# A change to a kernel

A Trainium2 kernel in raw Bass. Each change is traced through the code before it is run; then its result is given, and at the end why.

## The kernel

This version passes the check below.

~~~python
from contextlib import ExitStack
import concourse.bass as bass
from concourse import mybir
F32 = mybir.dt.float32
I32 = mybir.dt.int32
ALU = mybir.AluOpType
ACT = mybir.ActivationFunctionType
P = 128
FIELDS = 32
QUADS = P // FIELDS
BATCH = 512
DIM = 256
CHUNKS = DIM // P
GROUPS = BATCH // QUADS
PAIRS = GROUPS // 2
RING = 16
OCTET = 8
OCTETS = GROUPS // OCTET
OCTET_PAIRS = OCTET // 2
OCTET_COLS = OCTET * QUADS
BLOCK = 128
BLOCKS = BATCH // BLOCK
BLOCK_PAIRS = BLOCK // QUADS // 2
SLOTS = FIELDS // QUADS
H1 = 512
H2 = 256
N1 = H1 // P
N2 = H2 // P
DENSE = 16
U8 = mybir.dt.uint8
ROW_BYTES = DIM * 4
SP_GROUPS = (43, 84)
ACT_GROUPS = (64, 112)
SHARED_GROUP = 121
SHARED_BY_SP = 112
SINGLE_GROUPS = SP_GROUPS + (SHARED_GROUP,) + ACT_GROUPS
SP_ROWS = P * len(SP_GROUPS) + SHARED_BY_SP
ACT_ROWS = P * len(SINGLE_GROUPS) - SP_ROWS
LOAD = 32
ACT_ROWS_A_PAIR = 5
GATHERED = tuple(g for g in range(GROUPS) if g not in SINGLE_GROUPS)
IDLE_PASSES = 17
DOT_SHARE = ((0, 3), (3, 6), (6, 8), (8, 8))
def tower_kernel(nc, ids, single_ids, tables, dense, w1, w2, vectors, y):
    with ExitStack() as ctx:
        def sb(name, shape, dt=F32):
            return ctx.enter_context(nc.sbuf_tensor(name, shape, dt))
        def psum(name, shape):
            return ctx.enter_context(nc.psum_tensor(name, shape, F32))
        def sem(name):
            return ctx.enter_context(nc.semaphore(name))
        ids_sb = sb("ids_sb", [P, GROUPS + 1], I32)
        idx = sb("idx", [P, GROUPS], I32)
        ident = sb("ident", [P, P])
        rows = sb("rows", [P, RING, DIM])
        single_sb = sb("single_sb", [1, 2, SP_ROWS + ACT_ROWS], I32)
        row_at = sb("row_at", [1, SP_ROWS + ACT_ROWS], I32)
        single_rows = sb("single_rows", [P, len(SINGLE_GROUPS), DIM])
        xt = sb("xt", [P, 2, 2, DIM])
        z = sb("z", [P, SLOTS, BATCH])
        w1_sb = sb("w1_sb", [P, SLOTS, H1])
        w2_sb = sb("w2_sb", [P, N1, H2])
        vec_sb = sb("vec_sb", [P, N1 + 2 * N2])
        h1 = sb("h1", [P, N1, BLOCK])
        h2 = sb("h2", [P, N2, BLOCK])
        y_row = sb("y_row", [1, BATCH])
        single_u8 = single_rows[:].bitcast(U8)
        tables_u8 = tables.rearrange("r d -> (r d)").bitcast(U8)
        b1 = vec_sb[:, 0:N1]
        b2 = vec_sb[:, N1:N1 + N2]
        w3 = vec_sb[:, N1 + N2:N1 + 2 * N2]
        xt_ps = psum("xt_ps", [P, 2, 2, DIM])
        gram_ps = psum("gram_ps", [P, 2, OCTET, P])
        act_ps = psum("act_ps", [P, 4, BLOCK])
        dve_ps = psum("dve_ps", [P, 4, BLOCK])
        h1_ps = [act_ps[:, 0, :], dve_ps[:, 0, :], act_ps[:, 1, :], dve_ps[:, 1, :]]
        h2_ps = [act_ps[:, 2, :], dve_ps[:, 2, :]]
        y_ps = dve_ps[0:1, 3, :]
        ids_loaded = sem("ids_loaded")
        single_loaded = sem("single_loaded")
        dense_loaded = sem("dense_loaded")
        w1_loaded = sem("w1_loaded")
        w2_loaded = sem("w2_loaded")
        vec_loaded = sem("vec_loaded")
        idx_ready = sem("idx_ready")
        row_summed = sem("row_summed")
        row_at_ready = sem("row_at_ready")
        ident_zeroed = sem("ident_zeroed")
        ident_ready = sem("ident_ready")
        rows_landed = [sem(f"rows_landed_{n}") for n in range(RING)]
        single_landed = [sem(f"single_landed_{n}") for n in range(len(SINGLE_GROUPS))]
        transposed = sem("transposed")
        xt_ready = sem("xt_ready")
        xt_act = sem("xt_act")
        gram_done = sem("gram_done")
        z_dve = sem("z_dve")
        z_act = sem("z_act")
        h1_done = sem("h1_done")
        h1_act = sem("h1_act")
        h1_dve = sem("h1_dve")
        h2_done = sem("h2_done")
        h2_act = sem("h2_act")
        h2_dve = sem("h2_dve")
        y_done = sem("y_done")
        y_copied = sem("y_copied")
        y_stored = sem("y_stored")
        z_by_quad = z[:].rearrange("p s (g q) -> p q g s", q=QUADS)
        def copy_dots(copy, quads, first, count, part=(0, 8)):
            o, at = first // OCTET, first % OCTET
            pieces = [(q, jq) for q in quads for jq in range(QUADS)][part[0]:part[1]]
            for q, jq in pieces:
                lo = 1 if jq == 0 else 0
                j0 = FIELDS * q + SLOTS * jq
                last = copy(
                    z_by_quad[FIELDS * jq:FIELDS * (jq + 1), q, first:first + count, lo:SLOTS],
                    gram_ps[FIELDS * q:FIELDS * (q + 1), o % 2, at:at + count, j0 + lo:j0 + SLOTS])
            return last
        def fetch_rows(engine, kind, lo, hi):
            _, starts = nc.values_load_multi_w_load_instructions(
                row_at[:, lo:hi], engines=[kind], min_val=0, max_val=(tables.shape[0] - 1) * ROW_BYTES,
                skip_runtime_bounds_check_because="each DMA checks its own address against the table's end")
            for n, start in enumerate(starts):
                group, p = divmod(lo + n, P)
                yield engine.dma_start(single_u8[p:p + 1, group, :], tables_u8[bass.ds(start, ROW_BYTES)]
                                       ).then_inc(single_landed[group], 16)
        def stage_of(pair, delay):
            b, at = divmod(pair - delay - OCTET_PAIRS + 1, BLOCK_PAIRS)
            return b - 1 if at == 0 and 1 <= b < BLOCKS else None
        block = ctx.enter_context(nc.Block())
        @block.sync
        def _(sp):
            sp.dma_start(ids_sb[:], ids).then_inc(ids_loaded, 16)
            sp.wait_ge(row_at_ready, 1)
            for lo in range(0, SP_ROWS, LOAD):
                for _ in fetch_rows(sp, mybir.EngineType.SP, lo, min(lo + LOAD, SP_ROWS)):
                    pass
            sp.wait_ge(y_copied, BLOCKS)
            sp.dma_start(y.rearrange("b o -> o b"), y_row[:]).then_inc(y_stored, 16)
            sp.wait_ge(y_stored, 16)
        @block.gpsimd
        def _(pool):
            nc.gpsimd.memset(ident[:], 0.0).then_inc(ident_zeroed, 1)
            pool.wait_ge(ident_zeroed, 1)
            nc.gpsimd.affine_select(out=ident[:], in_=ident[:], compare_op=ALU.not_equal, fill=1.0,
                                    base=0, pattern=[[-1, P]], channel_multiplier=1).then_inc(ident_ready, 1)
            pool.wait_ge(idx_ready, 1)
            for n, g in enumerate(GATHERED):
                if n == RING:
                    pool.wait_ge(idx_ready, 2)
                if n >= RING:
                    pool.wait_ge(transposed, GATHERED[n - RING] + 1)
                pool.indirect_dma_start(rows[:, n % RING, :], None, tables,
                                        bass.IndirectOffsetOnAxis(idx[:, g:g + 1], 0)
                                        ).then_inc(rows_landed[n % RING], 16)
        @block.tensor
        def _(pe):
            def transpose_group(g, bank, place):
                if g in SINGLE_GROUPS:
                    n = SINGLE_GROUPS.index(g)
                    x = single_rows[:, n, :]
                    pe.wait_ge(single_landed[n], 16 * P)
                else:
                    n = GATHERED.index(g)
                    x = rows[:, n % RING, :]
                    pe.wait_ge(rows_landed[n % RING], 16 * (n // RING + 1))
                for k in range(CHUNKS):
                    last = nc.tensor.transpose(xt_ps[:, bank, place, P * k:P * (k + 1)],
                                               x[:, P * k:P * (k + 1)], ident[:])
                last.then_inc(transposed, 1)
            def gram_group(g, bank, place):
                for k in range(CHUNKS):
                    x = xt[:, bank, place, P * k:P * (k + 1)]
                    last = nc.tensor.matmul(gram_ps[:, g // OCTET % 2, g % OCTET, :], x, x,
                                            start=(k == 0), stop=(k == CHUNKS - 1))
                return last
            def transpose_pair(pair):
                for place in range(2):
                    transpose_group(2 * pair + place, pair % 2, place)
            def gram_pair(pair):
                octet = pair // OCTET_PAIRS
                if pair % OCTET_PAIRS == 0 and octet >= 2:
                    pe.wait_ge(z_dve, octet - 1)
                    pe.wait_ge(z_act, octet - 1)
                pe.wait_ge(xt_ready, pair + 1)
                gram_group(2 * pair, pair % 2, 0)
                gram_group(2 * pair + 1, pair % 2, 1).then_inc(gram_done, 1)
            def h1_part(b, m):
                if m == 0 and b:
                    pe.wait_ge(h2_act, b)
                elif m == 1 and b:
                    pe.wait_ge(y_copied, b)
                elif m >= 2:
                    pe.wait_ge(h1_dve if m % 2 else h1_act, 2 * b + 1)
                for s in range(SLOTS):
                    last = nc.tensor.matmul(h1_ps[m], w1_sb[:, s, P * m:P * (m + 1)],
                                            z[:, s, BLOCK * b:BLOCK * (b + 1)],
                                            start=(s == 0), stop=(s == SLOTS - 1))
                last.then_inc(h1_done, 1)
            def h1_first(b):
                octets = (b + 1) * BLOCK_PAIRS // OCTET_PAIRS
                pe.wait_ge(z_dve, octets)
                pe.wait_ge(z_act, octets)
                if b == 0:
                    pe.wait_ge(dense_loaded, 16)
                    pe.wait_ge(w1_loaded, 16 * SLOTS)
                h1_part(b, 0)
            def h2_all(b):
                if b == 0:
                    pe.wait_ge(w2_loaded, 16)
                pe.wait_ge(h1_act, 2 * b + 2)
                for m in range(N2):
                    for k in range(N1):
                        if m == 0 and k == N1 - 1:
                            pe.wait_ge(h1_dve, 2 * b + 2)
                        last = nc.tensor.matmul(h2_ps[m], w2_sb[:, k, P * m:P * (m + 1)],
                                                h1[:, k, :], start=(k == 0), stop=(k == N1 - 1))
                    last.then_inc(h2_done, 1)
            def y_all(b):
                if b == 0:
                    pe.wait_ge(vec_loaded, 16)
                pe.wait_ge(h2_dve, b + 1)
                for m in reversed(range(N2)):
                    if m == 0:
                        pe.wait_ge(h2_act, b + 1)
                    last = nc.tensor.matmul(y_ps, w3[:, m:m + 1], h2[:, m, :],
                                            start=(m == N2 - 1), stop=(m == 0))
                last.then_inc(y_done, 1)
            def mlp_at(pair):
                for stage, delay in ((h1_first, 0), (lambda b: h1_part(b, 1), 1), (lambda b: h1_part(b, 2), 2),
                                     (lambda b: h1_part(b, 3), 3), (h2_all, 5), (y_all, 6)):
                    b = stage_of(pair, delay)
                    if b is not None:
                        stage(b)
            pe.wait_ge(ident_ready, 1)
            transpose_pair(0)
            for pair in range(1, PAIRS - 1):
                transpose_pair(pair)
                gram_pair(pair - 1)
                mlp_at(pair)
            transpose_group(GROUPS - 2, 1, 0)
            gram_pair(PAIRS - 2)
            transpose_group(GROUPS - 1, 0, 0)
            pe.wait_ge(xt_ready, PAIRS)
            gram_group(GROUPS - 2, 1, 0)
            pe.wait_ge(xt_act, 1)
            gram_group(GROUPS - 1, 0, 0).then_inc(gram_done, 1)
            for _ in range(IDLE_PASSES):
                nc.tensor.transpose(xt_ps[:, 1, 0, 0:P], ident[:], ident[:])
            b = BLOCKS - 1
            h1_first(b)
            for m in range(1, N1):
                h1_part(b, m)
            h2_all(b)
            y_all(b)
        @block.vector
        def _(dve):
            dve.wait_ge(ids_loaded, 16)
            for lo, hi in ((0, RING + 1), (RING + 1, GROUPS)):
                nc.vector.tensor_tensor(idx[:, lo:hi], ids_sb[:, lo:hi],
                                        ids_sb[:, GROUPS:GROUPS + 1].to_broadcast([P, hi - lo]),
                                        ALU.add).then_inc(idx_ready, 1)
            dve.wait_ge(single_loaded, 16)
            nc.vector.tensor_tensor(row_at[:], single_sb[:, 0, :], single_sb[:, 1, :],
                                    ALU.add).then_inc(row_summed, 1)
            dve.wait_ge(row_summed, 1)
            nc.vector.tensor_scalar(row_at[:], row_at[:], ROW_BYTES, None, ALU.mult).then_inc(row_at_ready, 1)
            def copy_pair(pair):
                dve.wait_ge(transposed, 2 * pair + 2)
                nc.vector.tensor_copy(xt[:, pair % 2], xt_ps[:, pair % 2]).then_inc(xt_ready, 1)
            def dots(first, count, part):
                dve.wait_ge(gram_done, (first + count) // 2)
                return copy_dots(nc.vector.tensor_copy, (0, 1), first, count, part)
            def h1_relu(b, m):
                dve.wait_ge(h1_done, N1 * b + m + 1)
                nc.vector.tensor_scalar(h1[:, m, :], h1_ps[m], b1[:, m:m + 1], 0.0,
                                        ALU.add, ALU.max).then_inc(h1_dve, 1)
            def h2_relu(b):
                dve.wait_ge(h2_done, N2 * b + 2)
                nc.vector.tensor_scalar(h2[:, 1, :], h2_ps[1], b2[:, 1:2], 0.0,
                                        ALU.add, ALU.max).then_inc(h2_dve, 1)
            def y_copy(b):
                dve.wait_ge(y_done, b + 1)
                nc.vector.tensor_copy(y_row[:, BLOCK * b:BLOCK * (b + 1)], y_ps).then_inc(y_copied, 1)
            def mlp_at(pair):
                for stage, delay in ((lambda b: h1_relu(b, 1), 2), (lambda b: h1_relu(b, 3), 4),
                                     (h2_relu, 6), (y_copy, 7)):
                    b = stage_of(pair, delay)
                    if b is not None:
                        stage(b)
            for pair in range(PAIRS - 1):
                copy_pair(pair)
                if pair == 2:
                    dve.wait_ge(vec_loaded, 16)
                octet, at = divmod(pair - 1, OCTET_PAIRS)
                if octet >= 1 and DOT_SHARE[at][0] < DOT_SHARE[at][1]:
                    last = dots(OCTET * (octet - 1), OCTET, DOT_SHARE[at])
                    if DOT_SHARE[at][1] == 8:
                        last.then_inc(z_dve, 1)
                mlp_at(pair)
            dots(GROUPS - 2 * OCTET, OCTET, DOT_SHARE[2]).then_inc(z_dve, 1)
            octet = GROUPS - OCTET
            dots(octet, OCTET // 2, (0, 4))
            dve.wait_ge(transposed, GROUPS - 1)
            nc.vector.tensor_copy(xt[:, 1, 0], xt_ps[:, 1, 0]).then_inc(xt_ready, 1)
            dots(octet, OCTET // 2, (4, 8))
            dots(octet + OCTET // 2, OCTET // 2, (0, 8)).then_inc(z_dve, 1)
            b = BLOCKS - 1
            h1_relu(b, 1)
            h1_relu(b, 3)
            h2_relu(b)
            y_copy(b)
        @block.scalar
        def _(act):
            act.dma_start(single_sb[:], single_ids).then_inc(single_loaded, 16)
            act.dma_start(vec_sb[:], vectors).then_inc(vec_loaded, 16)
            act.dma_start(z[0:FIELDS, 0, :], dense).then_inc(dense_loaded, 16)
            def load_weights(pair):
                if pair < SLOTS:
                    act.wait_ge(transposed, 2 * pair + 2)
                    act.dma_start(w1_sb[:, pair, :], w1[:, pair, :]).then_inc(w1_loaded, 16)
                elif pair == SLOTS:
                    act.dma_start(w2_sb[:], w2.rearrange("(k p) n -> p k n", p=P)).then_inc(w2_loaded, 16)
            def all_rows():
                act.wait_ge(row_at_ready, 1)
                for lo in range(SP_ROWS, SP_ROWS + ACT_ROWS, LOAD):
                    yield from fetch_rows(act, mybir.EngineType.Activation, lo,
                                          min(lo + LOAD, SP_ROWS + ACT_ROWS))
            rows_left = all_rows()
            def some_rows(count):
                for _ in range(count):
                    next(rows_left, None)
            def dots(first, count, part):
                act.wait_ge(gram_done, (first + count) // 2)
                return copy_dots(nc.scalar.copy, (2, 3), first, count, part)
            def h1_relu(b, m):
                act.wait_ge(h1_done, N1 * b + m + 1)
                nc.scalar.activation(h1[:, m, :], h1_ps[m], ACT.Relu, bias=b1[:, m:m + 1]).then_inc(h1_act, 1)
            def h2_relu(b):
                act.wait_ge(h2_done, N2 * b + 1)
                nc.scalar.activation(h2[:, 0, :], h2_ps[0], ACT.Relu, bias=b2[:, 0:1]).then_inc(h2_act, 1)
            def mlp_at(pair):
                for stage, delay in ((lambda b: h1_relu(b, 0), 1), (lambda b: h1_relu(b, 2), 3), (h2_relu, 6)):
                    b = stage_of(pair, delay)
                    if b is not None:
                        stage(b)
            for pair in range(PAIRS - 1):
                load_weights(pair)
                if pair == 2:
                    act.wait_ge(vec_loaded, 16)
                octet, at = divmod(pair - 1, OCTET_PAIRS)
                if octet >= 1 and DOT_SHARE[at][0] < DOT_SHARE[at][1]:
                    last = dots(OCTET * (octet - 1), OCTET, DOT_SHARE[at])
                    if DOT_SHARE[at][1] == 8:
                        last.then_inc(z_act, 1)
                mlp_at(pair)
                some_rows(ACT_ROWS_A_PAIR)
            dots(GROUPS - 2 * OCTET, OCTET, DOT_SHARE[2]).then_inc(z_act, 1)
            octet = GROUPS - OCTET
            dots(octet, OCTET // 2, (0, 4))
            act.wait_ge(transposed, GROUPS)
            nc.scalar.copy(xt[:, 0, 0], xt_ps[:, 0, 0]).then_inc(xt_act, 1)
            dots(octet, OCTET // 2, (4, 8))
            dots(octet + OCTET // 2, OCTET // 2, (0, 8)).then_inc(z_act, 1)
            b = BLOCKS - 1
            h1_relu(b, 0)
            h1_relu(b, 2)
            h2_relu(b)
def interaction_weights(w_top1):
    import numpy as np
    out = np.zeros((QUADS, FIELDS, SLOTS, w_top1.shape[1]), w_top1.dtype)
    i, j = np.triu_indices(FIELDS, k=1)
    out[j // SLOTS, i, j % SLOTS] = w_top1[:len(i)]
    out[0, :DENSE, 0] = w_top1[len(i):]
    return out.reshape(P, SLOTS, -1)
def kernel(**inputs):
    import numpy as np
    import concourse.bacc as bacc
    from concourse.bass_utils import run_bass_kernel_spmd
    a = {name: np.asarray(x) for name, x in inputs.items()}
    tables = [a[f"tbl_{f}"] for f in range(FIELDS)]
    starts = np.cumsum([0] + [len(t) for t in tables[:-1]]).astype(np.int32)
    ids = a["ids"].reshape(GROUPS, QUADS, FIELDS).transpose(1, 2, 0).reshape(P, GROUPS)
    dense = np.zeros((FIELDS, BATCH), a["dense_ctx"].dtype)
    dense[:DENSE] = a["dense_ctx"].T
    arrays = {
        "ids": np.concatenate([ids, np.tile(starts, QUADS).reshape(P, 1)], axis=1),
        "single_ids": np.stack([ids[:, list(SINGLE_GROUPS)].T.reshape(-1),
                                np.tile(starts, QUADS * len(SINGLE_GROUPS))])[None],
        "tables": np.concatenate(tables, axis=0),
        "dense": dense,
        "w1": interaction_weights(a["W_top1"]),
        "w2": np.ascontiguousarray(a["W_top2"]),
        "vectors": np.ascontiguousarray(np.concatenate(
            [a[n].reshape(-1, P) for n in ("b_top1", "b_top2", "W_top3")], axis=0).T),
    }
    nc = bacc.Bacc("TRN2", target_bir_lowering=False, num_devices=1)
    args = [nc.dram_tensor(name, x.shape, mybir.dt.from_np(x.dtype), kind="ExternalInput").ap()
            for name, x in arrays.items()]
    y = nc.dram_tensor("y", (BATCH, 1), F32, kind="ExternalOutput").ap()
    tower_kernel(nc, *args, y)
    run = run_bass_kernel_spmd(nc, [arrays], core_ids=[0])
    return run.results[0]["y"]
~~~

## The check

Each version is built for the chip and then run in the instruction-level simulator with its race detector on. The run must end, and the outputs must be finite and agree with the reference within bounds. A version can fail by a data race, a semaphore race, a deadlock, NaN or inf, wrong values, a read of memory that it has not written, or a refusal by the build. The simulator fills memory that was never written with NaN and refuses most reads of bytes that still belong to an earlier tile.

## Change 1, to the kernel above

~~~diff
--- before.py
+++ after.py
@@ -3,6 +3,7 @@
 from concourse import mybir
 F32 = mybir.dt.float32
 I32 = mybir.dt.int32
+U8 = mybir.dt.uint8
 ALU = mybir.AluOpType
 ACT = mybir.ActivationFunctionType
 P = 128
@@ -12,36 +13,49 @@
 DIM = 256
 CHUNKS = DIM // P
 GROUPS = BATCH // QUADS
-PAIRS = GROUPS // 2
-RING = 16
-OCTET = 8
-OCTETS = GROUPS // OCTET
-OCTET_PAIRS = OCTET // 2
-OCTET_COLS = OCTET * QUADS
-BLOCK = 128
-BLOCKS = BATCH // BLOCK
-BLOCK_PAIRS = BLOCK // QUADS // 2
 SLOTS = FIELDS // QUADS
 H1 = 512
 H2 = 256
 N1 = H1 // P
 N2 = H2 // P
 DENSE = 16
-U8 = mybir.dt.uint8
 ROW_BYTES = DIM * 4
-SP_GROUPS = (43, 84)
-ACT_GROUPS = (64, 112)
-SHARED_GROUP = 121
-SHARED_BY_SP = 112
-SINGLE_GROUPS = SP_GROUPS + (SHARED_GROUP,) + ACT_GROUPS
-SP_ROWS = P * len(SP_GROUPS) + SHARED_BY_SP
-ACT_ROWS = P * len(SINGLE_GROUPS) - SP_ROWS
+LOOKED_UP = FIELDS - 1
+HOT_CHUNKS = 8
+BLOCK = 128
+BLOCKS = BATCH // BLOCK
+BLOCK_GROUPS = BLOCK // QUADS
+BLOCK_FETCHES = BLOCK_GROUPS - 1
+FETCHES = BLOCKS * BLOCK_FETCHES
+OWN = QUADS * LOOKED_UP
+PAIRS = FETCHES // 2
+RING = 16
+OCTET = 8
+SINGLE = (43, 84, 119)
+SP_ROWS = 352
+ACT_ROWS = P * len(SINGLE) - SP_ROWS
+ACT_ROW_PAIRS = range(20, 36)
 LOAD = 32
-ACT_ROWS_A_PAIR = 5
-GATHERED = tuple(g for g in range(GROUPS) if g not in SINGLE_GROUPS)
+GATHERED = tuple(n for n in range(FETCHES) if n not in SINGLE)
 IDLE_PASSES = 17
-DOT_SHARE = ((0, 3), (3, 6), (6, 8), (8, 8))
-def tower_kernel(nc, ids, single_ids, tables, dense, w1, w2, vectors, y):
+def group_of(fetch):
+    return fetch + fetch // BLOCK_FETCHES
+def groups_by(pair):
+    fetches = 2 * pair + 2
+    return fetches + fetches // BLOCK_FETCHES
+def dots_by_pair():
+    at = {}
+    for octet in range(GROUPS // OCTET - 1):
+        first = next(pair for pair in range(PAIRS + 2) if groups_by(pair - 2) >= OCTET * (octet + 1))
+        for n, part in enumerate(((0, 3), (3, 6), (6, 8))):
+            at.setdefault(first + n, []).append((octet, part))
+    return at
+DOTS_AT = dots_by_pair()
+BLOCK_READY = {b: 1 + max(pair for pair, work in DOTS_AT.items()
+                          for octet, _ in work if octet == (b + 1) * BLOCK_GROUPS // OCTET - 1)
+               for b in range(BLOCKS - 1)}
+def tower_kernel(nc, ids, single_ids, hot_ids, hot_table, tables, dense, w1, w2, vectors, y):
+    hot_rows = hot_table.shape[0] // HOT_CHUNKS
     with ExitStack() as ctx:
         def sb(name, shape, dt=F32):
             return ctx.enter_context(nc.sbuf_tensor(name, shape, dt))
@@ -49,14 +63,21 @@
             return ctx.enter_context(nc.psum_tensor(name, shape, F32))
         def sem(name):
             return ctx.enter_context(nc.semaphore(name))
-        ids_sb = sb("ids_sb", [P, GROUPS + 1], I32)
-        idx = sb("idx", [P, GROUPS], I32)
+        ids_sb = sb("ids_sb", [P, 2, FETCHES], I32)
+        idx = sb("idx", [P, FETCHES], I32)
         ident = sb("ident", [P, P])
         rows = sb("rows", [P, RING, DIM])
         single_sb = sb("single_sb", [1, 2, SP_ROWS + ACT_ROWS], I32)
         row_at = sb("row_at", [1, SP_ROWS + ACT_ROWS], I32)
-        single_rows = sb("single_rows", [P, len(SINGLE_GROUPS), DIM])
-        xt = sb("xt", [P, 2, 2, DIM])
+        single_rows = sb("single_rows", [P, len(SINGLE), DIM])
+        hot_ids_sb = sb("hot_ids_sb", [P, BATCH], I32)
+        hot_number_i = sb("hot_number_i", [P, HOT_CHUNKS], I32)
+        hot_number = sb("hot_number", [P, HOT_CHUNKS])
+        hot_sb = sb("hot_sb", [P, HOT_CHUNKS, DIM])
+        mask = sb("mask", [P, HOT_CHUNKS, BATCH])
+        hot_xt = sb("hot_xt", [P, CHUNKS, BATCH])
+        xt = sb("xt", [P, 2, 2, CHUNKS, QUADS, FIELDS])
+        last_xt = sb("last_xt", [P, 2, CHUNKS, QUADS, FIELDS])
         z = sb("z", [P, SLOTS, BATCH])
         w1_sb = sb("w1_sb", [P, SLOTS, H1])
         w2_sb = sb("w2_sb", [P, N1, H2])
@@ -69,15 +90,18 @@
         b1 = vec_sb[:, 0:N1]
         b2 = vec_sb[:, N1:N1 + N2]
         w3 = vec_sb[:, N1 + N2:N1 + 2 * N2]
-        xt_ps = psum("xt_ps", [P, 2, 2, DIM])
+        xt_ps = psum("xt_ps", [P, 2, 2, CHUNKS, P])
         gram_ps = psum("gram_ps", [P, 2, OCTET, P])
         act_ps = psum("act_ps", [P, 4, BLOCK])
         dve_ps = psum("dve_ps", [P, 4, BLOCK])
         h1_ps = [act_ps[:, 0, :], dve_ps[:, 0, :], act_ps[:, 1, :], dve_ps[:, 1, :]]
         h2_ps = [act_ps[:, 2, :], dve_ps[:, 2, :]]
         y_ps = dve_ps[0:1, 3, :]
+        hot_ps = [act_ps[:].rearrange("p a b -> p (a b)"), dve_ps[:].rearrange("p a b -> p (a b)")]
         ids_loaded = sem("ids_loaded")
         single_loaded = sem("single_loaded")
+        hot_ids_loaded = sem("hot_ids_loaded")
+        hot_loaded = [sem(f"hot_loaded_{n}") for n in range(2)]
         dense_loaded = sem("dense_loaded")
         w1_loaded = sem("w1_loaded")
         w2_loaded = sem("w2_loaded")
@@ -87,11 +111,19 @@
         row_at_ready = sem("row_at_ready")
         ident_zeroed = sem("ident_zeroed")
         ident_ready = sem("ident_ready")
+        numbered = sem("numbered")
+        number_ready = sem("number_ready")
+        mask_ready = sem("mask_ready")
+        looked_up = sem("looked_up")
+        hot_dve = sem("hot_dve")
+        hot_act = sem("hot_act")
         rows_landed = [sem(f"rows_landed_{n}") for n in range(RING)]
-        single_landed = [sem(f"single_landed_{n}") for n in range(len(SINGLE_GROUPS))]
+        single_landed = [sem(f"single_landed_{n}") for n in range(len(SINGLE))]
         transposed = sem("transposed")
         xt_ready = sem("xt_ready")
         xt_act = sem("xt_act")
+        hot_placed = sem("hot_placed")
+        hot_placed_last = sem("hot_placed_last")
         gram_done = sem("gram_done")
         z_dve = sem("z_dve")
         z_act = sem("z_act")
@@ -105,7 +137,7 @@
         y_copied = sem("y_copied")
         y_stored = sem("y_stored")
         z_by_quad = z[:].rearrange("p s (g q) -> p q g s", q=QUADS)
-        def copy_dots(copy, quads, first, count, part=(0, 8)):
+        def copy_dots(copy, quads, first, count, part):
             o, at = first // OCTET, first % OCTET
             pieces = [(q, jq) for q in quads for jq in range(QUADS)][part[0]:part[1]]
             for q, jq in pieces:
@@ -115,21 +147,31 @@
                     z_by_quad[FIELDS * jq:FIELDS * (jq + 1), q, first:first + count, lo:SLOTS],
                     gram_ps[FIELDS * q:FIELDS * (q + 1), o % 2, at:at + count, j0 + lo:j0 + SLOTS])
             return last
+        def copy_own(copy, bank, places):
+            return copy(
+                xt[:, bank, places].rearrange("p l k q f -> p (l k) q f")[:, :, :, 0:LOOKED_UP],
+                xt_ps[:, bank, places, :, 0:OWN].rearrange("p l k (q f) -> p (l k) q f", q=QUADS))
+        def copy_shared(copy, bank, place, fetch):
+            b, field = divmod(fetch, BLOCK_FETCHES)
+            return copy(last_xt[:, b % 2, :, :, field], xt_ps[:, bank, place, :, OWN:P])
         def fetch_rows(engine, kind, lo, hi):
             _, starts = nc.values_load_multi_w_load_instructions(
                 row_at[:, lo:hi], engines=[kind], min_val=0, max_val=(tables.shape[0] - 1) * ROW_BYTES,
                 skip_runtime_bounds_check_because="each DMA checks its own address against the table's end")
             for n, start in enumerate(starts):
-                group, p = divmod(lo + n, P)
-                yield engine.dma_start(single_u8[p:p + 1, group, :], tables_u8[bass.ds(start, ROW_BYTES)]
-                                       ).then_inc(single_landed[group], 16)
-        def stage_of(pair, delay):
-            b, at = divmod(pair - delay - OCTET_PAIRS + 1, BLOCK_PAIRS)
-            return b - 1 if at == 0 and 1 <= b < BLOCKS else None
+                at, p = divmod(lo + n, P)
+                yield engine.dma_start(single_u8[p:p + 1, at, :], tables_u8[bass.ds(start, ROW_BYTES)]
+                                       ).then_inc(single_landed[at], 16)
+        def block_at(pair, delay):
+            for b, ready in BLOCK_READY.items():
+                if ready + delay == pair:
+                    return b
+            return None
         block = ctx.enter_context(nc.Block())
         @block.sync
         def _(sp):
             sp.dma_start(ids_sb[:], ids).then_inc(ids_loaded, 16)
+            sp.dma_start(single_sb[:], single_ids).then_inc(single_loaded, 16)
             sp.wait_ge(row_at_ready, 1)
             for lo in range(0, SP_ROWS, LOAD):
                 for _ in fetch_rows(sp, mybir.EngineType.SP, lo, min(lo + LOAD, SP_ROWS)):
@@ -139,51 +181,70 @@
             sp.wait_ge(y_stored, 16)
         @block.gpsimd
         def _(pool):
+            nc.gpsimd.iota(hot_number_i[:], pattern=[[1, HOT_CHUNKS]], base=0,
+                           channel_multiplier=HOT_CHUNKS).then_inc(numbered, 1)
             nc.gpsimd.memset(ident[:], 0.0).then_inc(ident_zeroed, 1)
             pool.wait_ge(ident_zeroed, 1)
             nc.gpsimd.affine_select(out=ident[:], in_=ident[:], compare_op=ALU.not_equal, fill=1.0,
                                     base=0, pattern=[[-1, P]], channel_multiplier=1).then_inc(ident_ready, 1)
             pool.wait_ge(idx_ready, 1)
-            for n, g in enumerate(GATHERED):
+            for n, fetch in enumerate(GATHERED):
                 if n == RING:
                     pool.wait_ge(idx_ready, 2)
                 if n >= RING:
                     pool.wait_ge(transposed, GATHERED[n - RING] + 1)
                 pool.indirect_dma_start(rows[:, n % RING, :], None, tables,
-                                        bass.IndirectOffsetOnAxis(idx[:, g:g + 1], 0)
+                                        bass.IndirectOffsetOnAxis(idx[:, fetch:fetch + 1], 0)
                                         ).then_inc(rows_landed[n % RING], 16)
         @block.tensor
         def _(pe):
-            def transpose_group(g, bank, place):
-                if g in SINGLE_GROUPS:
-                    n = SINGLE_GROUPS.index(g)
+            def look_up():
+                for c in range(HOT_CHUNKS):
+                    if c % (HOT_CHUNKS // 2) == 0:
+                        pe.wait_ge(hot_loaded[c // (HOT_CHUNKS // 2)], 16)
+                    pe.wait_ge(mask_ready, c + 1)
+                    for k in range(CHUNKS):
+                        last = nc.tensor.matmul(hot_ps[k], hot_sb[0:hot_rows, c, P * k:P * (k + 1)],
+                                                mask[0:hot_rows, c, :],
+                                                start=(c == 0), stop=(c == HOT_CHUNKS - 1))
+                        if c == HOT_CHUNKS - 1:
+                            last.then_inc(looked_up, 1)
+            def transpose_fetch(fetch, bank, place):
+                if fetch in SINGLE:
+                    n = SINGLE.index(fetch)
                     x = single_rows[:, n, :]
                     pe.wait_ge(single_landed[n], 16 * P)
                 else:
-                    n = GATHERED.index(g)
+                    n = GATHERED.index(fetch)
                     x = rows[:, n % RING, :]
                     pe.wait_ge(rows_landed[n % RING], 16 * (n // RING + 1))
                 for k in range(CHUNKS):
-                    last = nc.tensor.transpose(xt_ps[:, bank, place, P * k:P * (k + 1)],
-                                               x[:, P * k:P * (k + 1)], ident[:])
+                    last = nc.tensor.transpose(xt_ps[:, bank, place, k, :], x[:, P * k:P * (k + 1)], ident[:])
                 last.then_inc(transposed, 1)
-            def gram_group(g, bank, place):
+            def gram_group(g, group_xt):
+                octet = g // OCTET
+                if g % OCTET == 0 and octet >= 2:
+                    pe.wait_ge(z_dve, octet - 1)
+                    pe.wait_ge(z_act, octet - 1)
                 for k in range(CHUNKS):
-                    x = xt[:, bank, place, P * k:P * (k + 1)]
-                    last = nc.tensor.matmul(gram_ps[:, g // OCTET % 2, g % OCTET, :], x, x,
+                    x = group_xt[:, k].rearrange("p q f -> p (q f)")
+                    last = nc.tensor.matmul(gram_ps[:, octet % 2, g % OCTET, :], x, x,
                                             start=(k == 0), stop=(k == CHUNKS - 1))
-                return last
+                last.then_inc(gram_done, 1)
+            def gram_last(b):
+                pe.wait_ge(hot_placed_last, b + 1)
+                gram_group(BLOCK_GROUPS * (b + 1) - 1, last_xt[:, b % 2])
             def transpose_pair(pair):
                 for place in range(2):
-                    transpose_group(2 * pair + place, pair % 2, place)
+                    transpose_fetch(2 * pair + place, pair % 2, place)
             def gram_pair(pair):
-                octet = pair // OCTET_PAIRS
-                if pair % OCTET_PAIRS == 0 and octet >= 2:
-                    pe.wait_ge(z_dve, octet - 1)
-                    pe.wait_ge(z_act, octet - 1)
                 pe.wait_ge(xt_ready, pair + 1)
-                gram_group(2 * pair, pair % 2, 0)
-                gram_group(2 * pair + 1, pair % 2, 1).then_inc(gram_done, 1)
+                pe.wait_ge(hot_placed, pair + 1)
+                for place in range(2):
+                    fetch = 2 * pair + place
+                    gram_group(group_of(fetch), xt[:, pair % 2, place])
+                    if (fetch + 1) % BLOCK_FETCHES == 0:
+                        gram_last(fetch // BLOCK_FETCHES)
             def h1_part(b, m):
                 if m == 0 and b:
                     pe.wait_ge(h2_act, b)
@@ -197,7 +258,7 @@
                                             start=(s == 0), stop=(s == SLOTS - 1))
                 last.then_inc(h1_done, 1)
             def h1_first(b):
-                octets = (b + 1) * BLOCK_PAIRS // OCTET_PAIRS
+                octets = (b + 1) * BLOCK_GROUPS // OCTET
                 pe.wait_ge(z_dve, octets)
                 pe.wait_ge(z_act, octets)
                 if b == 0:
@@ -227,25 +288,30 @@
                 last.then_inc(y_done, 1)
             def mlp_at(pair):
                 for stage, delay in ((h1_first, 0), (lambda b: h1_part(b, 1), 1), (lambda b: h1_part(b, 2), 2),
-                                     (lambda b: h1_part(b, 3), 3), (h2_all, 5), (y_all, 6)):
-                    b = stage_of(pair, delay)
+                                     (lambda b: h1_part(b, 3), 3), (h2_all, 5), (y_all, 7)):
+                    b = block_at(pair, delay)
                     if b is not None:
                         stage(b)
+            look_up()
             pe.wait_ge(ident_ready, 1)
             transpose_pair(0)
             for pair in range(1, PAIRS - 1):
                 transpose_pair(pair)
                 gram_pair(pair - 1)
                 mlp_at(pair)
-            transpose_group(GROUPS - 2, 1, 0)
             gram_pair(PAIRS - 2)
-            transpose_group(GROUPS - 1, 0, 0)
+            transpose_fetch(FETCHES - 2, 1, 0)
             pe.wait_ge(xt_ready, PAIRS)
-            gram_group(GROUPS - 2, 1, 0)
+            pe.wait_ge(hot_placed, PAIRS)
+            gram_group(group_of(FETCHES - 2), xt[:, 1, 0])
+            transpose_fetch(FETCHES - 1, 0, 0)
             pe.wait_ge(xt_act, 1)
-            gram_group(GROUPS - 1, 0, 0).then_inc(gram_done, 1)
+            pe.wait_ge(hot_placed, PAIRS + 1)
+            gram_group(group_of(FETCHES - 1), xt[:, 0, 0])
+            pe.wait_ge(xt_act, 2)
+            gram_last(BLOCKS - 1)
             for _ in range(IDLE_PASSES):
-                nc.tensor.transpose(xt_ps[:, 1, 0, 0:P], ident[:], ident[:])
+                nc.tensor.transpose(xt_ps[:, 1, 0, 0, :], ident[:], ident[:])
             b = BLOCKS - 1
             h1_first(b)
             for m in range(1, N1):
@@ -255,21 +321,36 @@
         @block.vector
         def _(dve):
             dve.wait_ge(ids_loaded, 16)
-            for lo, hi in ((0, RING + 1), (RING + 1, GROUPS)):
-                nc.vector.tensor_tensor(idx[:, lo:hi], ids_sb[:, lo:hi],
-                                        ids_sb[:, GROUPS:GROUPS + 1].to_broadcast([P, hi - lo]),
+            for lo, hi in ((0, RING + 1), (RING + 1, FETCHES)):
+                nc.vector.tensor_tensor(idx[:, lo:hi], ids_sb[:, 0, lo:hi], ids_sb[:, 1, lo:hi],
                                         ALU.add).then_inc(idx_ready, 1)
             dve.wait_ge(single_loaded, 16)
             nc.vector.tensor_tensor(row_at[:], single_sb[:, 0, :], single_sb[:, 1, :],
                                     ALU.add).then_inc(row_summed, 1)
             dve.wait_ge(row_summed, 1)
             nc.vector.tensor_scalar(row_at[:], row_at[:], ROW_BYTES, None, ALU.mult).then_inc(row_at_ready, 1)
+            dve.wait_ge(numbered, 1)
+            nc.vector.tensor_copy(hot_number[:], hot_number_i[:]).then_inc(number_ready, 1)
+            dve.wait_ge(number_ready, 1)
+            dve.wait_ge(hot_ids_loaded, 16)
+            for c in range(HOT_CHUNKS):
+                nc.vector.tensor_scalar(mask[0:hot_rows, c, :], hot_ids_sb[0:hot_rows, :],
+                                        hot_number[0:hot_rows, c:c + 1], None, ALU.is_equal).then_inc(mask_ready, 1)
+            dve.wait_ge(looked_up, CHUNKS)
+            nc.vector.tensor_copy(hot_xt[:, 1, :], hot_ps[1]).then_inc(hot_dve, 1)
             def copy_pair(pair):
                 dve.wait_ge(transposed, 2 * pair + 2)
-                nc.vector.tensor_copy(xt[:, pair % 2], xt_ps[:, pair % 2]).then_inc(xt_ready, 1)
+                for place in range(2):
+                    copy_shared(nc.vector.tensor_copy, pair % 2, place, 2 * pair + place)
+                copy_own(nc.vector.tensor_copy, pair % 2, slice(0, 2)).then_inc(xt_ready, 1)
             def dots(first, count, part):
-                dve.wait_ge(gram_done, (first + count) // 2)
+                dve.wait_ge(gram_done, first + count)
                 return copy_dots(nc.vector.tensor_copy, (0, 1), first, count, part)
+            def dots_at(pair):
+                for octet, part in DOTS_AT.get(pair, ()):
+                    last = dots(OCTET * octet, OCTET, part)
+                    if part[1] == 8:
+                        last.then_inc(z_dve, 1)
             def h1_relu(b, m):
                 dve.wait_ge(h1_done, N1 * b + m + 1)
                 nc.vector.tensor_scalar(h1[:, m, :], h1_ps[m], b1[:, m:m + 1], 0.0,
@@ -283,26 +364,22 @@
                 nc.vector.tensor_copy(y_row[:, BLOCK * b:BLOCK * (b + 1)], y_ps).then_inc(y_copied, 1)
             def mlp_at(pair):
                 for stage, delay in ((lambda b: h1_relu(b, 1), 2), (lambda b: h1_relu(b, 3), 4),
-                                     (h2_relu, 6), (y_copy, 7)):
-                    b = stage_of(pair, delay)
+                                     (h2_relu, 6), (y_copy, 8)):
+                    b = block_at(pair, delay)
                     if b is not None:
                         stage(b)
             for pair in range(PAIRS - 1):
                 copy_pair(pair)
                 if pair == 2:
                     dve.wait_ge(vec_loaded, 16)
-                octet, at = divmod(pair - 1, OCTET_PAIRS)
-                if octet >= 1 and DOT_SHARE[at][0] < DOT_SHARE[at][1]:
-                    last = dots(OCTET * (octet - 1), OCTET, DOT_SHARE[at])
-                    if DOT_SHARE[at][1] == 8:
-                        last.then_inc(z_dve, 1)
+                dots_at(pair)
                 mlp_at(pair)
-            dots(GROUPS - 2 * OCTET, OCTET, DOT_SHARE[2]).then_inc(z_dve, 1)
+            dots_at(PAIRS - 1)
             octet = GROUPS - OCTET
-            dots(octet, OCTET // 2, (0, 4))
-            dve.wait_ge(transposed, GROUPS - 1)
-            nc.vector.tensor_copy(xt[:, 1, 0], xt_ps[:, 1, 0]).then_inc(xt_ready, 1)
-            dots(octet, OCTET // 2, (4, 8))
+            dve.wait_ge(transposed, FETCHES - 1)
+            copy_shared(nc.vector.tensor_copy, 1, 0, FETCHES - 2)
+            copy_own(nc.vector.tensor_copy, 1, slice(0, 1)).then_inc(xt_ready, 1)
+            dots(octet, OCTET // 2, (0, 8))
             dots(octet + OCTET // 2, OCTET // 2, (0, 8)).then_inc(z_dve, 1)
             b = BLOCKS - 1
             h1_relu(b, 1)
@@ -311,9 +388,29 @@
             y_copy(b)
         @block.scalar
         def _(act):
-            act.dma_start(single_sb[:], single_ids).then_inc(single_loaded, 16)
+            act.dma_start(hot_ids_sb[0:hot_rows, :], hot_ids.to_broadcast([hot_rows, BATCH])
+                          ).then_inc(hot_ids_loaded, 16)
+            hot_by_row = hot_table.rearrange("(p c) d -> p c d", c=HOT_CHUNKS)
+            for n in range(2):
+                half = slice(n * HOT_CHUNKS // 2, (n + 1) * HOT_CHUNKS // 2)
+                act.dma_start(hot_sb[0:hot_rows, half, :], hot_by_row[:, half, :]).then_inc(hot_loaded[n], 16)
             act.dma_start(vec_sb[:], vectors).then_inc(vec_loaded, 16)
             act.dma_start(z[0:FIELDS, 0, :], dense).then_inc(dense_loaded, 16)
+            act.wait_ge(looked_up, 1)
+            nc.scalar.copy(hot_xt[:, 0, :], hot_ps[0]).then_inc(hot_act, 1)
+            def place_hot(pair):
+                if pair >= 2:
+                    act.wait_ge(gram_done, groups_by(pair - 2))
+                for place in range(2):
+                    s = QUADS * group_of(2 * pair + place)
+                    last = nc.scalar.copy(xt[:, pair % 2, place, :, :, LOOKED_UP], hot_xt[:, :, s:s + QUADS])
+                last.then_inc(hot_placed, 1)
+            def place_hot_last(b):
+                if b >= 2:
+                    act.wait_ge(gram_done, BLOCK_GROUPS * (b - 1))
+                s = QUADS * (BLOCK_GROUPS * (b + 1) - 1)
+                nc.scalar.copy(last_xt[:, b % 2, :, :, LOOKED_UP], hot_xt[:, :, s:s + QUADS]
+                               ).then_inc(hot_placed_last, 1)
             def load_weights(pair):
                 if pair < SLOTS:
                     act.wait_ge(transposed, 2 * pair + 2)
@@ -321,17 +418,24 @@
                 elif pair == SLOTS:
                     act.dma_start(w2_sb[:], w2.rearrange("(k p) n -> p k n", p=P)).then_inc(w2_loaded, 16)
             def all_rows():
-                act.wait_ge(row_at_ready, 1)
                 for lo in range(SP_ROWS, SP_ROWS + ACT_ROWS, LOAD):
                     yield from fetch_rows(act, mybir.EngineType.Activation, lo,
                                           min(lo + LOAD, SP_ROWS + ACT_ROWS))
             rows_left = all_rows()
-            def some_rows(count):
-                for _ in range(count):
-                    next(rows_left, None)
+            def some_rows(pair):
+                if pair in ACT_ROW_PAIRS:
+                    if pair == ACT_ROW_PAIRS[0]:
+                        act.wait_ge(row_at_ready, 1)
+                    for _ in range(ACT_ROWS // len(ACT_ROW_PAIRS)):
+                        next(rows_left)
             def dots(first, count, part):
-                act.wait_ge(gram_done, (first + count) // 2)
+                act.wait_ge(gram_done, first + count)
                 return copy_dots(nc.scalar.copy, (2, 3), first, count, part)
+            def dots_at(pair):
+                for octet, part in DOTS_AT.get(pair, ()):
+                    last = dots(OCTET * octet, OCTET, part)
+                    if part[1] == 8:
+                        last.then_inc(z_act, 1)
             def h1_relu(b, m):
                 act.wait_ge(h1_done, N1 * b + m + 1)
                 nc.scalar.activation(h1[:, m, :], h1_ps[m], ACT.Relu, bias=b1[:, m:m + 1]).then_inc(h1_act, 1)
@@ -340,25 +444,34 @@
                 nc.scalar.activation(h2[:, 0, :], h2_ps[0], ACT.Relu, bias=b2[:, 0:1]).then_inc(h2_act, 1)
             def mlp_at(pair):
                 for stage, delay in ((lambda b: h1_relu(b, 0), 1), (lambda b: h1_relu(b, 2), 3), (h2_relu, 6)):
-                    b = stage_of(pair, delay)
+                    b = block_at(pair, delay)
                     if b is not None:
                         stage(b)
+            act.wait_ge(hot_act, 1)
+            act.wait_ge(hot_dve, 1)
+            place_hot(0)
+            place_hot_last(0)
             for pair in range(PAIRS - 1):
+                if pair + 1 < PAIRS - 1:
+                    place_hot(pair + 1)
+                if 2 * pair % BLOCK_FETCHES in (6, 7) and pair > BLOCK_FETCHES // 2:
+                    place_hot_last(2 * pair // BLOCK_FETCHES)
                 load_weights(pair)
                 if pair == 2:
                     act.wait_ge(vec_loaded, 16)
-                octet, at = divmod(pair - 1, OCTET_PAIRS)
-                if octet >= 1 and DOT_SHARE[at][0] < DOT_SHARE[at][1]:
-                    last = dots(OCTET * (octet - 1), OCTET, DOT_SHARE[at])
-                    if DOT_SHARE[at][1] == 8:
-                        last.then_inc(z_act, 1)
+                dots_at(pair)
                 mlp_at(pair)
-                some_rows(ACT_ROWS_A_PAIR)
-            dots(GROUPS - 2 * OCTET, OCTET, DOT_SHARE[2]).then_inc(z_act, 1)
+                some_rows(pair)
+            dots_at(PAIRS - 1)
+            for n, (bank, done) in enumerate(((1, PAIRS - 3), (0, PAIRS - 2))):
+                act.wait_ge(gram_done, groups_by(done))
+                s = QUADS * group_of(FETCHES - 2 + n)
+                nc.scalar.copy(xt[:, bank, 0, :, :, LOOKED_UP], hot_xt[:, :, s:s + QUADS]).then_inc(hot_placed, 1)
             octet = GROUPS - OCTET
             dots(octet, OCTET // 2, (0, 4))
-            act.wait_ge(transposed, GROUPS)
-            nc.scalar.copy(xt[:, 0, 0], xt_ps[:, 0, 0]).then_inc(xt_act, 1)
+            act.wait_ge(transposed, FETCHES)
+            copy_own(nc.scalar.copy, 0, slice(0, 1)).then_inc(xt_act, 1)
+            copy_shared(nc.scalar.copy, 0, 0, FETCHES - 1).then_inc(xt_act, 1)
             dots(octet, OCTET // 2, (4, 8))
             dots(octet + OCTET // 2, OCTET // 2, (0, 8)).then_inc(z_act, 1)
             b = BLOCKS - 1
@@ -379,13 +492,22 @@
     a = {name: np.asarray(x) for name, x in inputs.items()}
     tables = [a[f"tbl_{f}"] for f in range(FIELDS)]
     starts = np.cumsum([0] + [len(t) for t in tables[:-1]]).astype(np.int32)
-    ids = a["ids"].reshape(GROUPS, QUADS, FIELDS).transpose(1, 2, 0).reshape(P, GROUPS)
+    sample = np.zeros((P, FETCHES), np.int64)
+    field = np.zeros((P, FETCHES), np.int64)
+    for fetch in range(FETCHES):
+        b, shared_field = divmod(fetch, BLOCK_FETCHES)
+        sample[:OWN, fetch] = QUADS * group_of(fetch) + np.arange(OWN) // LOOKED_UP
+        field[:OWN, fetch] = np.arange(OWN) % LOOKED_UP
+        sample[OWN:, fetch] = BLOCK * (b + 1) - QUADS + np.arange(QUADS)
+        field[OWN:, fetch] = shared_field
+    ids = np.stack([a["ids"][sample, field], starts[field]], axis=1)
     dense = np.zeros((FIELDS, BATCH), a["dense_ctx"].dtype)
     dense[:DENSE] = a["dense_ctx"].T
     arrays = {
-        "ids": np.concatenate([ids, np.tile(starts, QUADS).reshape(P, 1)], axis=1),
-        "single_ids": np.stack([ids[:, list(SINGLE_GROUPS)].T.reshape(-1),
-                                np.tile(starts, QUADS * len(SINGLE_GROUPS))])[None],
+        "ids": np.ascontiguousarray(ids),
+        "single_ids": np.ascontiguousarray(ids[:, :, list(SINGLE)].transpose(1, 2, 0).reshape(1, 2, -1)),
+        "hot_ids": np.ascontiguousarray(a["ids"][:, LOOKED_UP]).reshape(1, BATCH),
+        "hot_table": np.ascontiguousarray(tables[LOOKED_UP]),
         "tables": np.concatenate(tables, axis=0),
         "dense": dense,
         "w1": interaction_weights(a["W_top1"]),
~~~

### Trace

1. Hunks in order.
- Constants: FETCHES=124, PAIRS=62, OWN=124, LOOKED_UP=31, SINGLE=(43,84,119), ACT_ROWS=32; new DOTS_AT, BLOCK_READY.
- Buffers: new hot_* tensors, `mask`, `last_xt`; `xt` and `xt_ps` reshaped; `hot_ps` aliases `act_ps` and `dve_ps`.
- New semaphores: hot_*, numbered, number_ready, mask_ready, looked_up.
- `copy_own`, `copy_shared`, `block_at`.
- SP loads `single_sb`; Pool adds `iota`.
- PE: `look_up`, `gram_done` per group, `gram_last`, reordered tail.
- DVE: mask, `hot_xt[:, 1]`, `copy_pair` in three copies, `dots_at`.
- ACT: hot loads, `place_hot`, `place_hot_last`, `some_rows`, tail.
- Host: new id layout, `hot_ids`, `hot_table`.

2. Schedule. groups_by(p)=2p+2+(2p+2)//31. Octet o starts at first=p+2, with the smallest p reaching 8(o+1) groups. Octets 0..14 start at 5, 9, 13, 17, 21, 25, 29, 32, 36, 40, 44, 48, 52, 56, 60. (Octet 3: groups_by(15)=33; octet 7: groups_by(30)=64; octet 11: groups_by(46)=97; octet 14: groups_by(58)=121.) Each octet has parts at first, first+1, first+2. BLOCK_READY is {0:20, 1:35, 2:51}. The largest stage pair is 51+8=59, inside the loop 0..60.

3. Octet 14 has parts at pairs 60, 61, 62. The loop `for pair in range(PAIRS - 1)` covers 0..60 and `dots_at(PAIRS - 1)` covers 61. Is pair 62 ever issued? No line calls `dots_at(62)` on either engine. Rechecking the start: groups_by(57)=116+3=119, below 120, and groups_by(58)=118+3=121, so first=60. The search `range(PAIRS + 2)` includes 60. Part (6,8) of octet 14 lands in `DOTS_AT[62]` and is never emitted, and that part carries `last.then_inc(z_dve, 1)` and `last.then_inc(z_act, 1)`.

4. Count of z_dve. Octets 0..13 finish at pairs 7..58 and give 14 increments. Octet 14 gives none. The tail `dots(octet + OCTET // 2, OCTET // 2, (0, 8)).then_inc(z_dve, 1)` gives one more, so the total is 15; z_act has the same count. The passing code closed octet 14 with `dots(GROUPS - 2 * OCTET, OCTET, DOT_SHARE[2]).then_inc(z_dve, 1)`, which the diff replaces with `dots_at(PAIRS - 1)`, holding only part (3,6). In the PE tail `h1_first(3)` computes octets=4*32//8=16 and executes `pe.wait_ge(z_dve, 16)`. The semaphore stops at 15, so this can never be met. The z waits outside `h1_first(3)` need at most 14: `gram_group` for g=120 asks octet-1=14, supplied at pair 58. The hang is certain if the run gets that far; the remaining steps look for an earlier fault.

5. Build checks. PSUM: `xt_ps` is 4 KiB, `gram_ps` 8 KiB, `act_ps` and `dve_ps` 2 KiB each, 16 KiB as before. `hot_ps[k]` is 512 fp32, one bank. New SBUF is about 16+8+4+2+2 KiB, on a total near 90 KiB. `copy_own` merges `(l k)` over adjacent dims with strides that compose, leaving three free dims. Whether `tbl_31` has at most 1024 rows and a multiple of 8 is not in the printed lines. The `is_equal` with an int32 stream and an fp32 pointer scalar matches the Trainium skill, "VectorE: DVE Perf Modes", where integer operands are converted to fp32. No refusal follows from the printed lines.

6. Look-up. `iota` gives p*8+c, matching `"(p c) d -> p c d"`. The matmuls read only `0:hot_rows`, which the DMAs and mask ops write. ACT reads `act_ps` after `looked_up` 1 (k=0 closed) while PE may still write `dve_ps`, another bank. DVE reads `dve_ps` after `looked_up` 2. The later `h1_part` writes into these banks come after `hot_placed`, which ACT raises only after `act.wait_ge(hot_act, 1)` and `act.wait_ge(hot_dve, 1)`. That orders the alias.

7. `xt_ps` reuse in the loop. `transpose_pair(p)` follows `gram_pair(p-2)`, which waited for `xt_ready` p-1, raised by the last of the three DVE copies of pair p-2. `copy_pair(p)` overwrites `xt` bank p%2 after `transposed` 2p+2; those transposes follow the grams of pair p-2, and the Trainium skill, "TensorE: Matmul & The Clock Gate", states that matmuls start and end in program order. `place_hot(p)` writes column 31 after `gram_done` groups_by(p-2), disjoint from DVE's columns 0..30.

8. Does `place_hot` block a cycle? In ACT trip p, `place_hot(p+1)` needs the grams of pair p-1. PE issues those in its trip p, needing `hot_placed` p, which is the increment of `place_hot(p-1)`, issued earlier. Grams at an octet boundary need z of two octets back: g=16 (pair 8) needs z 1, given at trip 7, before ACT trip 9 waits on pair 8. Group 64 (pair 31) needs z 7, octet 6, done at trip 31, before trip 32. No cycle there.

9. `last_xt`. `place_hot_last` fires where 2p%31 is 6 or 7 and p>15: p=19 (38, b=1), p=34 (68, b=2), p=50 (100, b=3). `gram_last(b)` runs at pairs 15, 30, 46 and in the tail, each after its placement. DVE's first write to slot 0 for b=2 is fetch 62, pair 31, far after `gram_last(0)`; slot 1 for b=3 is fetch 93, after `gram_last(1)` at pair 30. The `copy_shared` writes by DVE that `gram_last` reads precede the `copy_own` that raises `xt_ready` on the same queue; that of fetch 123 is ACT's, and PE waits for `xt_act` 2 before `gram_last(3)`. These close.

10. MLP stages for b=0. PE `h1_first` at trip 20 needs z 4, given at trip 19. `h2_all` at 25 needs h1_dve 2 (trip 24). `y_all` at 27 needs the h2 relus of trip 26. ACT `h2_relu` at trip 26 follows `place_hot(27)`, needing the grams of pair 25 from PE trip 26; available. DVE `y_copy` at 28 follows. Single rows: ACT issues 16*2=32 rows at trips 20..35 into slot 2, needed at fetch 119; SP gives 96 of them, so 16*128 is reached.

11. Tail. PE `gram_pair(60)` needs `hot_placed` 61: `place_hot(0..60)` gives 61. Fetch 122 goes to bank 1, last read by `copy_pair(59)`, covered by `xt_ready` 61. ACT's tail copies wait groups_by(59)=123 and groups_by(60)=125, giving `hot_placed` 62 and 63. DVE copies fetch 122 and raises `xt_ready` 62. Fetch 123 goes to bank 0, ACT raises `xt_act` twice, `gram_last(3)` brings `gram_done` to 128. Octet 15 uses `gram_ps` slot 1, octet 14 slot 0, so the unread part of octet 14 is not overwritten. Both engines finish octet 15 and reach 15.

12. Weighing. No earlier race or refusal follows from the printed lines; a refusal over a new access pattern or the table shape remains possible. The missing part (6,8) also leaves `z` columns of groups 112..119 unwritten, but PE would read them only past `pe.wait_ge(z_dve, 16)`. The forecast is a deadlock on every schedule: PE stops in `h1_first(3)` with z_dve at 15, DVE and ACT stop on `h1_done`, and SP stops on `y_copied`.

Verdict before the run: it deadlocks (chance of passing: 2 in 100).

### Result

The version deadlocked.

~~~text
DeadlockException: Deadlock detected!
simulate(): machine quiescent with 12 timeline(s) still parked — deadlock:
  Core 0: PE is stuck at I-2596 (EventSemaphore, just before kernel.py:256): z_dve (Sem145) is 15 and must be >= 16. Everything found on this core that adds to it has run; DVE I-3120 (TensorCopy, kernel.py:146) is the last in program order.
  Core 0: SP is stuck at I-1123 (DMACopy, kernel.py:180): y_copied (Sem154) is 3 and must be >= 4. DVE I-3128 (TensorCopy, kernel.py:364) would add 1, but comes 3 instructions after I-3122, where DVE is stuck.
  Core 0: ACT is stuck at I-3650 (Activation, kernel.py:441): h1_done (Sem147) is 12 and must be >= 13. PE I-2604 (Matmult, kernel.py:256) would add 1, but comes 8 instructions after I-2596, where PE is stuck; 3 more instructions would add to it.
  Core 0: DVE is stuck at I-3122 (Tenso
~~~

## Trying a fix

Steps 3 and 4 found it: PE at I-2596 holds `z_dve` at 15 against 16; ACT's `h1_done` 12 of 13 and SP's `y_copied` 3 of 4 follow. The DVE line is cut. Both engines need octet 14's part (6, 8), so both tails must issue `dots_at(PAIRS)`.

~~~diff
--- before.py
+++ after.py
@@ -376,4 +376,5 @@
                 mlp_at(pair)
             dots_at(PAIRS - 1)
+            dots_at(PAIRS)
             octet = GROUPS - OCTET
             dve.wait_ge(transposed, FETCHES - 1)
@@ -464,4 +465,5 @@
                 some_rows(pair)
             dots_at(PAIRS - 1)
+            dots_at(PAIRS)
             for n, (bank, done) in enumerate(((1, PAIRS - 3), (0, PAIRS - 2))):
                 act.wait_ge(gram_done, groups_by(done))
~~~

Each engine now closes octet 14 and then octet 15, so `z_dve` and `z_act` both reach 16 and the missing `z` columns are written. The added copies wait on `gram_done` 120, which PE reaches in trip 59 without them, so no new cycle appears. They read `gram_ps` slot 0 while octet 15 fills slot 1. The remaining risk is a hidden fault in the last block or in the values, which the deadlock kept from being compared. Chance of passing: 90 in 100.

The patched version passed the check.

The run confirms that `z_dve` and `z_act` reach their waits of 16, that no second fault was hidden in the last block, and that the outputs agree with the reference; the patched version was not run on a chip. The patch cures the fault and gives up no part of the change. `dots_by_pair` is another place to mend: it could keep octet 14's last part at pair 61.

## Why change 1 failed

The rule comes from the code: every part in a schedule table has to be issued, and the increments issued have to reach the largest wait. The old kernel was protected by `dots(GROUPS - 2 * OCTET, OCTET, DOT_SHARE[2]).then_inc(z_dve, 1)` and its `z_act` twin. A chip would hang too (not run): the Trainium skill, "Debugging Trainium Hangs", names unsatisfiable semaphore waits as a cause of hangs.

The trace in hindsight. Steps 3 and 4 decided the case, and both hold. One figure in step 5 is false: the printed SBUF shapes add up to between 102 and 103 KiB per partition, not near 90 KiB. That still fits and did not affect the verdict. Step 5 left open the shape of `tbl_31`, and step 12 left open a refusal over a new access pattern. The patched version passed, which settles both doubts for the build and the simulator. The unwritten `z` pieces noted in step 12 are written in the patched version.

To carry over. When fixed tail calls are replaced by a computed schedule table such as `DOTS_AT`, check that the loop or the tail visits every key of the table; here the largest key, 62, was past the last index visited, 61. Then count the increments of each semaphore against its largest wait.
